# A change to a kernel

A Trainium2 kernel in raw Bass. Each change is traced through the code before it is run; then its result is given, and at the end why.

## The inputs

From the reference program:

~~~python
kernel_name = 'mk_seq_preln_d1_jaxref_r8_57d99f'
~~~

The reference program's inputs, by name, type and shape:

~~~text
L0_attn_x: float32 [16, 512, 128]
L0_attn_wq_w: float32 [128, 128]
L0_attn_wq_b: float32 [128]
L0_attn_wk_w: float32 [128, 128]
L0_attn_wk_b: float32 [128]
L0_attn_wv_w: float32 [128, 128]
L0_attn_wv_b: float32 [128]
L0_attn_wo_w: float32 [128, 128]
L0_attn_wo_b: float32 [128]
L0_ffn_w_gate: float32 [352, 128]
L0_ffn_w_up: float32 [352, 128]
L0_ffn_w_down: float32 [128, 352]
~~~

## The kernel

This version passes the check below.

~~~python
from contextlib import ExitStack
import concourse.bass as bass
from concourse import mybir
F32 = mybir.dt.float32
I32 = mybir.dt.int32
ALU = mybir.AluOpType
ACT = mybir.ActivationFunctionType
AX = mybir.AxisListType
P = 128
FP4_BLOCK = 16
FP4_MAX = 6.0
SCALE_FLOOR = 1e-12
LN_EPS = 1e-5
ROUNDER = 1.5 * 2.0 ** 22
EXPONENT_BITS = 0x7F800000
SHRINK = 1.0 + 2.0 ** -22
def block_kernel(nc, x, wq_w, wq_b, wk_w, wk_b, wv_w, wv_b, wo_w, wo_b, w_gate, w_up, w_down, out):
    B, S, D = x.shape
    H = 2
    DH = D // H
    I = w_gate.shape[0]
    T = S // P
    SLOTS = H * T
    LOGIT_SCALE = float(DH) ** -0.5
    assert D == P and T == 4 and LOGIT_SCALE == 0.125
    CHUNKS = [(c, min(P, I - c)) for c in range(0, I, P)]
    NC = len(CHUNKS)
    XB = S // FP4_BLOCK
    DB = D // FP4_BLOCK
    HB = I // FP4_BLOCK
    WCOLS = 2 * NC * D + I
    WB = WCOLS // FP4_BLOCK
    with ExitStack() as ctx:
        def sb(name, shape, dt=F32):
            return ctx.enter_context(nc.sbuf_tensor(name, shape, dt))
        def bank(name):
            return ctx.enter_context(nc.psum_tensor(name, [P, 512], F32))
        def sem(name):
            return ctx.enter_context(nc.semaphore(name))
        def sems(name, n):
            return [sem(f"{name}{i}") for i in range(n)]
        ident = sb("ident", [P, P])
        ones = sb("ones", [P, P])
        half_power = sb("half_power", [P, T])
        w_raw = sb("w_raw", [P, 4, P])
        wqT = sb("wqT", [P, P])
        wkT = sb("wkT", [P, P])
        wvT = sb("wvT", [P, P])
        woT = sb("woT", [P, P])
        wo_heads = sb("wo_heads", [P, H, P])
        bq = sb("bq", [P, 1])
        bq_scaled = sb("bq_scaled", [P, 1])
        bk = sb("bk", [P, 1])
        bv = sb("bv", [P, 1])
        bo_row = sb("bo_row", [1, P])
        bv_wide = sb("bv_wide", [P, P])
        out_bias = sb("out_bias", [P, P])
        fw = sb("fw", [P, WCOLS])
        fw_v = sb("fw_v", [P, WCOLS])
        fw_m = sb("fw_m", [P, WCOLS])
        fw_amax = sb("fw_amax", [P, WB])
        fw_scale = sb("fw_scale", [P, WB])
        fw_shrunk = sb("fw_shrunk", [P, WB])
        fw_inv = sb("fw_inv", [P, WB])
        gateT = sb("gateT", [P, I])
        upT = sb("upT", [P, I])
        downT = sb("downT", [P, NC, P])
        x_in = sb("x_in", [P, T, D])
        stats1 = sb("stats1", [P, T, 6])
        moments1 = sb("moments1", [P, T, 2])
        neg_mean1 = sb("neg_mean1", [P, T])
        var_eps1 = sb("var_eps1", [P, T])
        rstd1 = sb("rstd1", [P, T])
        x_norm = sb("x_norm", [P, T, D])
        x_normT = sb("x_normT", [P, S])
        q_head = [sb(f"q_head{h}", [P, S]) for h in range(H)]
        kT = sb("kT", [P, S])
        v = sb("v", [P, T, D])
        neg_max = sb("neg_max", [P, SLOTS])
        row_sum = sb("row_sum", [P, SLOTS])
        probs = [sb(f"probs{i}", [P, S]) for i in range(2)]
        probsT = sb("probsT", [P, H, T, S])
        x_bias = sb("x_bias", [P, T, D])
        inv_sum = sb("inv_sum", [P, SLOTS])
        attnT = sb("attnT", [P, S])
        x_mid = sb("x_mid", [P, T, D])
        x_half = sb("x_half", [P, T, D])
        stats2 = sb("stats2", [P, T, 6])
        moments2 = sb("moments2", [P, T, 2])
        neg_mean2 = sb("neg_mean2", [P, T])
        var_eps2 = sb("var_eps2", [P, T])
        rstd2 = sb("rstd2", [P, T])
        u = sb("u", [P, S])
        u_amax = sb("u_amax", [P, XB])
        u_scale = sb("u_scale", [P, XB])
        u_shrunk = sb("u_shrunk", [P, XB])
        u_inv = sb("u_inv", [P, XB])
        u_v = sb("u_v", [P, S])
        u_m = sb("u_m", [P, S])
        uT = sb("uT", [P, S])
        x_res = sb("x_res", [P, S])
        tanh_g = [sb(f"tanh_g{i}", [P, I]) for i in range(2)]
        gated = [sb(f"gated{i}", [P, I]) for i in range(2)]
        hid = [sb(f"hid{i}", [P, I]) for i in range(T)]
        hid_v = [sb(f"hid_v{i}", [P, I]) for i in range(T)]
        hid_m = [sb(f"hid_m{i}", [P, I]) for i in range(T)]
        hid_amax = sb("hid_amax", [P, T, HB])
        hid_scale = sb("hid_scale", [P, T, HB])
        hid_shrunk = sb("hid_shrunk", [P, T, HB])
        hid_inv = sb("hid_inv", [P, T, HB])
        hidT = [sb(f"hidT{i}", [P, NC, P]) for i in range(2)]
        y = sb("y", [P, T, D])
        ps_score = [bank(f"ps_score{i}") for i in range(2)]
        ps_probsT = [bank(f"ps_probsT{i}") for i in range(2)]
        ps_a = bank("ps_a")
        ps_b = bank("ps_b")
        ps_gate = bank("ps_gate")
        ps_up = bank("ps_up")
        ident_zeroed, ident_ready, consts_ready = sem("ident_zeroed"), sem("ident_ready"), sem("consts_ready")
        w_loaded, fw_loaded, fw_cleared = sem("w_loaded"), sem("fw_loaded"), sem("fw_cleared")
        fw_step, w_transposed, w_copied = sem("fw_step"), sem("w_transposed"), sem("w_copied")
        bias_wide, bias_product, setup_done = sem("bias_wide"), sem("bias_product"), sem("setup_done")
        x_loaded = sem("x_loaded")
        stats1_done, moments1_done, terms1_done, rstd1_done = sem("stats1_done"), sem("moments1_done"), sem("terms1_done"), sem("rstd1_done")
        x_norm_done, x_normT_psum, x_normT_done = sem("x_norm_done"), sem("x_normT_psum"), sem("x_normT_done")
        q_psum, k_psum, v_psum = sem("q_psum"), sem("k_psum"), sem("v_psum")
        q_done, k_done, v_done = sem("q_done"), sem("k_done"), sem("v_done")
        score_psum = sems("score_psum", SLOTS)
        max_done = sems("max_done", SLOTS)
        probs_done = sems("probs_done", SLOTS)
        probsT_psum = sems("probsT_psum", SLOTS)
        probsT_done = sems("probsT_done", SLOTS)
        inv_sum_done = sem("inv_sum_done")
        attn_psum, attn_done = sem("attn_psum"), sem("attn_done")
        proj_psum, proj_head0, x_mid_done = sems("proj_psum", 2), sem("proj_head0"), sem("x_mid_done")
        x_bias_done = sem("x_bias_done")
        stats2_done, moments2_done, terms2_done, rstd2_done = sem("stats2_done"), sem("moments2_done"), sem("terms2_done"), sem("rstd2_done")
        u_done, u_amax_done, u_scale_done, u_inv_done = sem("u_done"), sem("u_amax_done"), sem("u_scale_done"), sem("u_inv_done")
        u_v_done, u_bits_done, u_m_done = sem("u_v_done"), sem("u_bits_done"), sem("u_m_done")
        u_sum_done, u_grid_done, u_fp4_done = sem("u_sum_done"), sem("u_grid_done"), sem("u_fp4_done")
        uT_psum, uT_done, x_res_done = sem("uT_psum"), sem("uT_done"), sem("x_res_done")
        gate_psum, up_psum = sems("gate_psum", T), sems("up_psum", T)
        tanh_done, hid_done = sems("tanh_done", T), sems("hid_done", T)
        hid_inv_done = sems("hid_inv_done", T)
        hid_v_done, hid_sum_done = sems("hid_v_done", T), sems("hid_sum_done", T)
        hid_fp4_done = sems("hid_fp4_done", T)
        gated_done, hid_amax_done, hid_scale_done, hid_bits_done = sem("gated_done"), sem("hid_amax_done"), sem("hid_scale_done"), sem("hid_bits_done")
        hid_m_done, hid_grid_done = sem("hid_m_done"), sem("hid_grid_done")
        hidT_psum, hidT_done = sems("hidT_psum", T), sems("hidT_done", T)
        down_psum, y_done, y_stored = sem("down_psum"), sem("y_done"), sem("y_stored")
        def wait(eng, semaphore, n):
            if not (isinstance(n, int) and n <= 0):
                eng.wait_ge(semaphore, n)
        def nth(n, t):
            return T * (n - 1) + t + 1
        def blocks(ap):
            return ap.rearrange("p (b k) -> p b k", k=FP4_BLOCK)
        def per_block(ap, n):
            return ap.unsqueeze(2).to_broadcast([P, n, FP4_BLOCK])
        def steps(eng, step):
            def one(n):
                step(n, prepare=n + 1 < B, attend=n < B, join=0 <= n - 1 < B, feed=0 <= n - 2 < B)
            first, last = 3, B - 1
            for n in range(first):
                one(n)
            with eng.Fori(first, last) as n:
                step(n, prepare=True, attend=True, join=True, feed=True)
            for n in range(last, B + 2):
                one(n)
        block = ctx.enter_context(nc.Block())
        @block.sync
        def _(sp):
            sp.dma_start(x_in[:, :, :], x[0].rearrange("(t p) d -> p t d", p=P)).then_inc(x_loaded, 16)
            for i, w in enumerate((wq_w, wk_w, wv_w, wo_w)):
                sp.dma_start(w_raw[:, i, :], w).then_inc(w_loaded, 16)
            for col, b in ((bq, wq_b), (bk, wk_b), (bv, wv_b)):
                sp.dma_start(col[:, :], b.rearrange("(p a) -> p a", a=1)).then_inc(w_loaded, 16)
            sp.dma_start(bo_row[:, :], wo_b.rearrange("(a n) -> a n", a=1)).then_inc(w_loaded, 16)
            sp.wait_ge(fw_cleared, 1)
            for i, w in enumerate((w_gate, w_up)):
                for c, (r0, rows) in enumerate(CHUNKS):
                    col = (i * NC + c) * D
                    sp.dma_start(fw[0:rows, col:col + D], w[r0:r0 + rows, :]).then_inc(fw_loaded, 16)
            sp.dma_start(fw[:, 2 * NC * D:WCOLS], w_down).then_inc(fw_loaded, 16)
            def step(n, prepare, attend, join, feed):
                if prepare:
                    wait(sp, x_bias_done, n + 1)
                    wait(sp, x_norm_done, n + 1)
                    src = x[n + 1] if isinstance(n, int) else x[bass.ds(n + 1, 1)].rearrange("a s d -> (a s) d")
                    sp.dma_start(x_in[:, :, :], src.rearrange("(t p) d -> p t d", p=P)).then_inc(x_loaded, 16)
                if feed:
                    wait(sp, y_done, n - 1)
                    dst = out[n - 2] if isinstance(n, int) else out[bass.ds(n - 2, 1)].rearrange("a s d -> (a s) d")
                    sp.dma_start(dst.rearrange("(t p) d -> p t d", p=P), y[:, :, :]).then_inc(y_stored, 16)
            steps(sp, step)
            sp.wait_ge(y_stored, 16 * B)
        @block.gpsimd
        def _(pool):
            pool.memset(ident[:, :], 0.0).then_inc(ident_zeroed, 1)
            pool.memset(fw[:, :], 0.0).then_inc(fw_cleared, 1)
            pool.memset(ones[:, :], 1.0).then_inc(consts_ready, 1)
            pool.memset(half_power[:, :], -0.5).then_inc(consts_ready, 1)
            pool.memset(wo_heads[:, :, :], 0.0).then_inc(consts_ready, 1)
            for h in range(H):
                pool.memset(q_head[h][:, :], 0.0).then_inc(consts_ready, 1)
            pool.wait_ge(ident_zeroed, 1)
            pool.affine_select(out=ident[:, :], in_=ident[:, :], compare_op=ALU.not_equal, fill=1.0,
                               base=0, pattern=[[-1, P]], channel_multiplier=1).then_inc(ident_ready, 1)
            def normalise1(n):
                wait(pool, x_normT_psum, n)
                wait(pool, terms1_done, n + 1)
                pool.wait_ge(consts_ready, 2)
                pool.tensor_tensor(rstd1[:, :], var_eps1[:, :], half_power[:, :], ALU.pow).then_inc(rstd1_done, 1)
                pool.wait_ge(consts_ready, 2)
                wait(pool, rstd1_done, n + 1)
                for t in range(T):
                    ins = pool.tensor_scalar(x_norm[:, t, :], x_in[:, t, :], neg_mean1[:, t:t + 1],
                                             rstd1[:, t:t + 1], ALU.add, ALU.mult)
                ins.then_inc(x_norm_done, 1)
            def scale_hidden(n, t):
                if not isinstance(n, int) or n >= 3:
                    wait(pool, hidT_psum[t], n - 2)
                wait(pool, hid_inv_done[t], n - 1)
                pool.tensor_tensor(blocks(hid_v[t][:, :]), blocks(hid[t][:, :]), per_block(hid_inv[:, t, :], HB),
                                   ALU.mult).then_inc(hid_v_done[t], 1)
            def fp4_hidden(n, t):
                wait(pool, hid_sum_done[t], n - 1)
                pool.tensor_tensor(hid_v[t][:, :], hid_v[t][:, :], hid_m[t][:, :], ALU.subtract).then_inc(hid_grid_done, 1)
                wait(pool, hid_grid_done, nth(n - 1, t))
                pool.tensor_tensor(blocks(hid_v[t][:, :]), blocks(hid_v[t][:, :]), per_block(hid_scale[:, t, :], HB),
                                   ALU.mult).then_inc(hid_fp4_done[t], 1)
            normalise1(0)
            def step(n, prepare, attend, join, feed):
                if feed:
                    scale_hidden(n, 0)
                    scale_hidden(n, 1)
                    fp4_hidden(n, 0)
                    scale_hidden(n, 2)
                    fp4_hidden(n, 1)
                if join:
                    wait(pool, terms2_done, n)
                    pool.tensor_tensor(rstd2[:, :], var_eps2[:, :], half_power[:, :], ALU.pow).then_inc(rstd2_done, 1)
                    pool.wait_ge(consts_ready, 2)
                    wait(pool, rstd2_done, n)
                    for t in range(T):
                        ins = pool.tensor_scalar(u[:, t * D:(t + 1) * D], x_mid[:, t, :], neg_mean2[:, t:t + 1],
                                                 rstd2[:, t:t + 1], ALU.add, ALU.mult)
                    ins.then_inc(u_done, 1)
                if attend:
                    if join:
                        wait(pool, x_mid_done, n)
                    if isinstance(n, int) and n == 0:
                        pool.wait_ge(setup_done, 1)
                    pool.tensor_tensor(x_bias[:, :, :], x_in[:, :, :],
                                       out_bias[:, :].unsqueeze(1).to_broadcast([P, T, D]),
                                       ALU.add).then_inc(x_bias_done, 1)
                if feed:
                    scale_hidden(n, 3)
                    fp4_hidden(n, 2)
                if join:
                    wait(pool, u_inv_done, n)
                    pool.tensor_tensor(blocks(u_v[:, :]), blocks(u[:, :]), per_block(u_inv[:, :], XB),
                                       ALU.mult).then_inc(u_v_done, 1)
                if feed:
                    fp4_hidden(n, 3)
                if prepare:
                    normalise1(n + 1)
                if join:
                    wait(pool, u_sum_done, n)
                    pool.tensor_tensor(u_v[:, :], u_v[:, :], u_m[:, :], ALU.subtract).then_inc(u_grid_done, 1)
                    wait(pool, u_grid_done, n)
                    pool.tensor_tensor(blocks(u_v[:, :]), blocks(u_v[:, :]), per_block(u_scale[:, :], XB),
                                       ALU.mult).then_inc(u_fp4_done, 1)
            steps(pool, step)
        @block.scalar
        def _(act):
            def copy_normT(n):
                wait(act, x_normT_psum, n + 1)
                act.activation(x_normT[:, :], ps_a[:, :], ACT.Copy).then_inc(x_normT_done, 1)
            def exp(n, s):
                wait(act, max_done[s], n + 1)
                if s >= 2:
                    wait(act, probsT_psum[s - 2], n + 1)
                else:
                    wait(act, probsT_psum[SLOTS - 2 + s], n)
                act.activation(probs[s % 2][:, :], ps_score[s % 2][:, :], ACT.Exp, bias=neg_max[:, s:s + 1],
                               accum_out=row_sum[:, s:s + 1]).then_inc(probs_done[s], 1)
            def copy_probsT(n, s):
                h, qt = divmod(s, T)
                wait(act, probsT_psum[s], n + 1)
                act.activation(probsT[:, h, :, qt * P:(qt + 1) * P],
                               ps_probsT[s % 2][:, :].rearrange("p (k q) -> p k q", k=T),
                               ACT.Copy).then_inc(probsT_done[s], 1)
            def tanh(n, t):
                wait(act, gate_psum[t], n - 1)
                act.activation(tanh_g[t % 2][:, :], ps_gate[:, 0:I], ACT.Tanh, scale=0.5).then_inc(tanh_done[t], 1)
            def copy_hidT(n, t):
                wait(act, hidT_psum[t], n - 1)
                full = (NC - 1) * P
                act.activation(hidT[t % 2][:, 0:NC - 1, :].rearrange("p c n -> p (c n)"), ps_a[:, 0:full], ACT.Copy)
                act.activation(hidT[t % 2][0:CHUNKS[-1][1], NC - 1, :], ps_a[0:CHUNKS[-1][1], full:full + P],
                               ACT.Copy).then_inc(hidT_done[t], 1)
            copy_normT(0)
            act.wait_ge(w_copied, 6)
            act.wait_ge(consts_ready, 5)
            def step(n, prepare, attend, join, feed):
                if feed:
                    tanh(n, 0)
                if attend:
                    wait(act, q_psum, n + 1)
                    for h in range(H):
                        rows = slice(h * DH, (h + 1) * DH)
                        ins = act.activation(q_head[h][rows, :], ps_b[rows, :], ACT.Identity,
                                             bias=bq_scaled[rows, :], scale=LOGIT_SCALE)
                    ins.then_inc(q_done, 1)
                    wait(act, k_psum, n + 1)
                    act.activation(kT[:, :], ps_a[:, :], ACT.Identity, bias=bk[:, :]).then_inc(k_done, 1)
                if feed:
                    tanh(n, 1)
                if attend:
                    exp(n, 0)
                if join:
                    wait(act, attn_psum, n)
                    act.activation(attnT[:, :], ps_a[:, :], ACT.Copy).then_inc(attn_done, 1)
                if feed:
                    tanh(n, 2)
                if attend:
                    wait(act, v_psum, n + 1)
                    act.activation(v[:, :, :].rearrange("p t d -> p (t d)"), ps_b[:, :], ACT.Copy).then_inc(v_done, 1)
                    exp(n, 1)
                    copy_probsT(n, 0)
                if feed:
                    tanh(n, 3)
                if attend:
                    exp(n, 2)
                    copy_probsT(n, 1)
                if feed:
                    copy_hidT(n, 0)
                if attend:
                    exp(n, 3)
                    copy_probsT(n, 2)
                if feed:
                    copy_hidT(n, 1)
                if attend:
                    exp(n, 4)
                    copy_probsT(n, 3)
                if feed:
                    copy_hidT(n, 2)
                if attend:
                    exp(n, 5)
                    copy_probsT(n, 4)
                if feed:
                    copy_hidT(n, 3)
                if attend:
                    exp(n, 6)
                    copy_probsT(n, 5)
                    exp(n, 7)
                    copy_probsT(n, 6)
                    copy_probsT(n, 7)
                if join:
                    wait(act, uT_psum, n)
                    act.activation(uT[:, :], ps_b[:, :], ACT.Copy).then_inc(uT_done, 1)
                if prepare:
                    copy_normT(n + 1)
            steps(act, step)
        @block.vector
        def _(dve):
            def fp4_scales(amax, scale, shrunk, inv, amax_done, scale_done, inv_done, n, doubled):
                k = 2.0 if doubled else 1.0
                wait(dve, amax_done, n)
                dve.tensor_scalar(shrunk, amax, SHRINK / FP4_MAX, k * SCALE_FLOOR, ALU.mult, ALU.max)
                dve.tensor_scalar(scale, amax, 1.0 / (k * FP4_MAX), SCALE_FLOOR, ALU.mult, ALU.max).then_inc(scale_done, 1)
                wait(dve, scale_done, n)
                dve.reciprocal(inv, shrunk).then_inc(inv_done, 1)
            def fp4_round(value, m, bits_done, m_done, sum_done, n):
                dve.tensor_scalar(m.bitcast(I32), value.bitcast(I32), EXPONENT_BITS, None,
                                  ALU.bitwise_and).then_inc(bits_done, 1)
                wait(dve, bits_done, n)
                dve.tensor_scalar(m, m, ROUNDER, ROUNDER, ALU.mult, ALU.max).then_inc(m_done, 1)
                wait(dve, m_done, n)
                dve.tensor_tensor(value, value, m, ALU.add).then_inc(sum_done, 1)
            dve.wait_ge(w_loaded, 8 * 16)
            dve.tensor_scalar(bq_scaled[:, :], bq[:, :], LOGIT_SCALE, None, ALU.mult).then_inc(w_copied, 1)
            dve.wait_ge(consts_ready, 5)
            dve.tensor_scalar(bv_wide[:, :], ones[:, :], bv[:, 0:1], None, ALU.mult).then_inc(bias_wide, 1)
            dve.wait_ge(w_transposed, 1)
            for i, w in enumerate((wqT, wkT, wvT, woT)):
                dve.tensor_copy(w[:, :], ps_score[0][:, i * P:(i + 1) * P]).then_inc(w_copied, 1)
            for h in range(H):
                rows = slice(h * DH, (h + 1) * DH)
                ins = dve.tensor_copy(wo_heads[rows, h, :], ps_score[0][rows, 3 * P:4 * P])
            ins.then_inc(w_copied, 1)
            dve.wait_ge(bias_product, 1)
            dve.tensor_copy(out_bias[:, :], ps_score[1][:, 0:P]).then_inc(setup_done, 1)
            def statistics1(n):
                wait(dve, x_loaded, 16 * (n + 1))
                for t in range(T):
                    ins = dve.bn_stats(stats1[:, t, :], x_in[:, t, :])
                ins.then_inc(stats1_done, 1)
                dve.wait_ge(x_loaded, 16)
                wait(dve, stats1_done, n + 1)
                for t in range(T):
                    ins = dve.bn_aggr(moments1[:, t, :], stats1[:, t, :])
                ins.then_inc(moments1_done, 1)
                wait(dve, moments1_done, n + 1)
                wait(dve, x_norm_done, n)
                dve.tensor_scalar(neg_mean1[:, :], moments1[:, :, 0], -1.0, None, ALU.mult)
                dve.tensor_scalar(var_eps1[:, :], moments1[:, :, 1], LN_EPS, None, ALU.add).then_inc(terms1_done, 1)
            statistics1(0)
            dve.wait_ge(fw_loaded, (2 * NC + 1) * 16)
            dve.tensor_reduce(fw_amax[:, :], blocks(fw[:, :]), AX.X, ALU.max,
                              apply_absolute_value=True).then_inc(fw_step, 1)
            dve.wait_ge(fw_step, 1)
            dve.tensor_scalar(fw_shrunk[:, :], fw_amax[:, :], SHRINK / FP4_MAX, SCALE_FLOOR, ALU.mult, ALU.max)
            dve.tensor_scalar(fw_scale[:, :], fw_amax[:, :], 1.0 / FP4_MAX, SCALE_FLOOR, ALU.mult, ALU.max).then_inc(fw_step, 1)
            dve.wait_ge(fw_step, 2)
            dve.reciprocal(fw_inv[:, :], fw_shrunk[:, :]).then_inc(fw_step, 1)
            dve.wait_ge(fw_step, 3)
            dve.tensor_tensor(blocks(fw_v[:, :]), blocks(fw[:, :]), per_block(fw_inv[:, :], WB), ALU.mult).then_inc(fw_step, 1)
            dve.wait_ge(fw_step, 4)
            dve.tensor_scalar(fw_m[:, :].bitcast(I32), fw_v[:, :].bitcast(I32), EXPONENT_BITS, None,
                              ALU.bitwise_and).then_inc(fw_step, 1)
            dve.wait_ge(fw_step, 5)
            dve.tensor_scalar(fw_m[:, :], fw_m[:, :], ROUNDER, ROUNDER, ALU.mult, ALU.max).then_inc(fw_step, 1)
            dve.wait_ge(fw_step, 6)
            dve.tensor_tensor(fw_v[:, :], fw_v[:, :], fw_m[:, :], ALU.add).then_inc(fw_step, 1)
            dve.wait_ge(fw_step, 7)
            dve.tensor_tensor(fw_v[:, :], fw_v[:, :], fw_m[:, :], ALU.subtract).then_inc(fw_step, 1)
            dve.wait_ge(fw_step, 8)
            dve.tensor_tensor(blocks(fw_v[:, :]), blocks(fw_v[:, :]), per_block(fw_scale[:, :], WB), ALU.mult).then_inc(fw_step, 1)
            dve.wait_ge(w_transposed, 4)
            dve.tensor_copy(gateT[:, :], ps_gate[:, 0:I])
            dve.tensor_copy(upT[:, :], ps_up[:, 0:I])
            dve.tensor_copy(downT[:, 0:NC - 1, :].rearrange("p c n -> p (c n)"), ps_probsT[0][:, 0:(NC - 1) * P])
            dve.tensor_copy(downT[0:CHUNKS[-1][1], NC - 1, :],
                            ps_probsT[0][0:CHUNKS[-1][1], (NC - 1) * P:NC * P]).then_inc(setup_done, 1)
            def row_max(n, s):
                wait(dve, score_psum[s], n + 1)
                wait(dve, probs_done[s], n)
                dve.tensor_reduce(neg_max[:, s:s + 1], ps_score[s % 2][:, :], AX.X, ALU.max,
                                  negate=True).then_inc(max_done[s], 1)
            def gate(n, t):
                b = t % 2
                wait(dve, tanh_done[t], n - 1)
                dve.scalar_tensor_tensor(gated[b][:, :], tanh_g[b][:, :], 1.0, ps_gate[:, 0:I],
                                         ALU.add, ALU.mult).then_inc(gated_done, 1)
                wait(dve, gated_done, nth(n - 1, t))
                wait(dve, up_psum[t], n - 1)
                dve.tensor_tensor(hid[t][:, :], gated[b][:, :], ps_up[:, 0:I], ALU.mult).then_inc(hid_done[t], 1)
                wait(dve, hid_done[t], n - 1)
                dve.tensor_reduce(hid_amax[:, t, :], blocks(hid[t][:, :]), AX.X, ALU.max,
                                  apply_absolute_value=True).then_inc(hid_amax_done, 1)
                fp4_scales(hid_amax[:, t, :], hid_scale[:, t, :], hid_shrunk[:, t, :], hid_inv[:, t, :],
                           hid_amax_done, hid_scale_done, hid_inv_done[t], nth(n - 1, t), doubled=True)
            def rounder(n, t):
                wait(dve, hid_v_done[t], n - 1)
                fp4_round(hid_v[t][:, :], hid_m[t][:, :], hid_bits_done, hid_m_done, hid_sum_done[t], nth(n - 1, t))
            def step(n, prepare, attend, join, feed):
                if feed:
                    gate(n, 0)
                    gate(n, 1)
                if attend:
                    row_max(n, 0)
                if feed:
                    rounder(n, 0)
                    gate(n, 2)
                if attend:
                    row_max(n, 1)
                if feed:
                    rounder(n, 1)
                if join:
                    for t in range(T):
                        if t % 2 == 0:
                            wait(dve, proj_psum[t // 2], n)
                        bank_ = (ps_b, ps_a)[t // 2]
                        c = (t % 2) * H * D
                        if t == 0:
                            wait(dve, x_bias_done, n)
                        ins = dve.scalar_tensor_tensor(x_half[:, t, :], bank_[:, c:c + D], inv_sum[:, t:t + 1],
                                                       x_bias[:, t, :], ALU.mult, ALU.add)
                    ins.then_inc(proj_head0, 1)
                    wait(dve, proj_head0, n)
                    for t in range(T):
                        bank_ = (ps_b, ps_a)[t // 2]
                        c = (t % 2) * H * D + D
                        ins = dve.scalar_tensor_tensor(x_mid[:, t, :], bank_[:, c:c + D], inv_sum[:, T + t:T + t + 1],
                                                       x_half[:, t, :], ALU.mult, ALU.add)
                    ins.then_inc(x_mid_done, 1)
                    wait(dve, x_mid_done, n)
                    for t in range(T):
                        ins = dve.bn_stats(stats2[:, t, :], x_mid[:, t, :])
                    ins.then_inc(stats2_done, 1)
                    dve.wait_ge(x_loaded, 16)
                    wait(dve, stats2_done, n)
                    for t in range(T):
                        ins = dve.bn_aggr(moments2[:, t, :], stats2[:, t, :])
                    ins.then_inc(moments2_done, 1)
                    wait(dve, moments2_done, n)
                    dve.tensor_scalar(neg_mean2[:, :], moments2[:, :, 0], -1.0, None, ALU.mult)
                    dve.tensor_scalar(var_eps2[:, :], moments2[:, :, 1], LN_EPS, None, ALU.add).then_inc(terms2_done, 1)
                if feed:
                    gate(n, 3)
                if attend:
                    row_max(n, 2)
                if feed:
                    rounder(n, 2)
                if attend:
                    row_max(n, 3)
                if join:
                    wait(dve, u_done, n)
                    dve.tensor_reduce(u_amax[:, :], blocks(u[:, :]), AX.X, ALU.max,
                                      apply_absolute_value=True).then_inc(u_amax_done, 1)
                    fp4_scales(u_amax[:, :], u_scale[:, :], u_shrunk[:, :], u_inv[:, :],
                               u_amax_done, u_scale_done, u_inv_done, n, doubled=False)
                if feed:
                    rounder(n, 3)
                if attend:
                    row_max(n, 4)
                    row_max(n, 5)
                if join:
                    wait(dve, u_v_done, n)
                    fp4_round(u_v[:, :], u_m[:, :], u_bits_done, u_m_done, u_sum_done, n)
                if prepare:
                    statistics1(n + 1)
                if attend:
                    row_max(n, 6)
                    row_max(n, 7)
                    wait(dve, probs_done[SLOTS - 1], n + 1)
                    dve.reciprocal(inv_sum[:, :], row_sum[:, :]).then_inc(inv_sum_done, 1)
                if feed:
                    wait(dve, down_psum, n - 1)
                    if not isinstance(n, int) or n >= 3:
                        wait(dve, y_stored, 16 * (n - 2))
                    dve.tensor_tensor(y[:, :, :].rearrange("p t d -> p (t d)"), ps_b[:, :], x_res[:, :],
                                      ALU.add).then_inc(y_done, 1)
                if join:
                    if feed:
                        wait(dve, y_done, n - 1)
                    dve.tensor_copy(x_res[:, :], x_mid[:, :, :].rearrange("p t d -> p (t d)")).then_inc(x_res_done, 1)
            steps(dve, step)
        @block.tensor
        def _(pe):
            pe.wait_ge(ident_ready, 1)
            pe.wait_ge(w_loaded, 8 * 16)
            for i in range(4):
                ins = pe.transpose(ps_score[0][:, i * P:(i + 1) * P], w_raw[:, i, :], ident[:, :])
            ins.then_inc(w_transposed, 1)
            pe.wait_ge(consts_ready, 1)
            pe.wait_ge(bias_wide, 1)
            pe.wait_ge(w_copied, 5)
            pe.matmul(ps_score[1][:, 0:P], bv_wide[:, :], woT[:, :], start=True, stop=False)
            pe.matmul(ps_score[1][:, 0:P], ones[0:1, :], bo_row[:, :], start=False, stop=True).then_inc(bias_product, 1)
            def transpose_norm(n):
                wait(pe, x_norm_done, n + 1)
                for t in range(T):
                    ins = pe.transpose(ps_a[:, t * P:(t + 1) * P], x_norm[:, t, :], ident[:, :])
                ins.then_inc(x_normT_psum, 1)
            transpose_norm(0)
            pe.wait_ge(fw_step, 9)
            for dst, i in ((ps_gate, 0), (ps_up, 1)):
                for c, (r0, rows) in enumerate(CHUNKS):
                    col = (i * NC + c) * D
                    ins = pe.transpose(dst[:, r0:r0 + rows], fw_v[0:rows, col:col + D], ident[0:rows, 0:rows])
                ins.then_inc(w_transposed, 1)
            for c, (r0, rows) in enumerate(CHUNKS):
                col = 2 * NC * D + r0
                ins = pe.transpose(ps_probsT[0][0:rows, c * P:(c + 1) * P], fw_v[:, col:col + rows], ident[:, :])
            ins.then_inc(w_transposed, 1)
            pe.wait_ge(setup_done, 2)
            pe.wait_ge(w_copied, 6)
            def scores(n, s):
                h, qt = divmod(s, T)
                if s >= 2:
                    wait(pe, probs_done[s - 2], n + 1)
                else:
                    wait(pe, probs_done[SLOTS - 2 + s], n)
                pe.matmul(ps_score[s % 2][:, :], q_head[h][:, qt * P:(qt + 1) * P], kT[:, :],
                          start=True, stop=True).then_inc(score_psum[s], 1)
            def transpose_probs(n, s):
                wait(pe, probs_done[s], n + 1)
                if s >= 2:
                    wait(pe, probsT_done[s - 2], n + 1)
                else:
                    wait(pe, probsT_done[SLOTS - 2 + s], n)
                for k in range(T):
                    ins = pe.transpose(ps_probsT[s % 2][:, k * P:(k + 1) * P], probs[s % 2][:, k * P:(k + 1) * P], ident[:, :])
                ins.then_inc(probsT_psum[s], 1)
            def gate_up(n, t):
                if t >= 1:
                    wait(pe, hid_done[t - 1], n - 1)
                elif not isinstance(n, int) or n >= 3:
                    wait(pe, hid_done[T - 1], n - 2)
                pe.matmul(ps_gate[:, 0:I], uT[:, t * P:(t + 1) * P], gateT[:, :], start=True, stop=True).then_inc(gate_psum[t], 1)
                pe.matmul(ps_up[:, 0:I], uT[:, t * P:(t + 1) * P], upT[:, :], start=True, stop=True).then_inc(up_psum[t], 1)
            def transpose_hidden(n, t):
                wait(pe, hid_fp4_done[t], n - 1)
                if t >= 1:
                    wait(pe, hidT_done[t - 1], n - 1)
                for c, (r0, rows) in enumerate(CHUNKS):
                    ins = pe.transpose(ps_a[0:rows, c * P:(c + 1) * P], hid_v[t][:, r0:r0 + rows], ident[:, :])
                ins.then_inc(hidT_psum[t], 1)
            def down(n, t):
                wait(pe, hidT_done[t], n - 1)
                for c, (r0, rows) in enumerate(CHUNKS):
                    ins = pe.matmul(ps_b[:, t * P:(t + 1) * P], hidT[t % 2][0:rows, c, :], downT[0:rows, c, :],
                                    start=(c == 0), stop=(c == NC - 1))
                if t == T - 1:
                    ins.then_inc(down_psum, 1)
            def step(n, prepare, attend, join, feed):
                if join or feed:
                    wait(pe, uT_done, n - 1)
                if feed:
                    gate_up(n, 0)
                if attend:
                    wait(pe, x_normT_done, n + 1)
                    pe.matmul(ps_b[:, :], wqT[:, :], x_normT[:, :], start=True, stop=True).then_inc(q_psum, 1)
                    pe.matmul(ps_a[:, :], wkT[:, :], x_normT[:, :], start=True, stop=True).then_inc(k_psum, 1)
                if feed:
                    gate_up(n, 1)
                if attend:
                    wait(pe, q_done, n + 1)
                    wait(pe, k_done, n + 1)
                    scores(n, 0)
                if join:
                    wait(pe, probsT_done[SLOTS - 1], n)
                    for k in range(T):
                        for h in range(H):
                            ins = pe.matmul(ps_a[h * DH:(h + 1) * DH, :], v[:, k, h * DH:(h + 1) * DH],
                                            probsT[:, h, k, :], start=(k == 0), stop=(k == T - 1))
                    ins.then_inc(attn_psum, 1)
                if feed:
                    gate_up(n, 2)
                if attend:
                    for t in range(T):
                        ins = pe.matmul(ps_b[:, t * P:(t + 1) * P], x_normT[:, t * P:(t + 1) * P], wvT[:, :],
                                        start=True, stop=True)
                    ins.then_inc(v_psum, 1)
                    scores(n, 1)
                    transpose_probs(n, 0)
                if join:
                    wait(pe, attn_done, n)
                    if attend:
                        wait(pe, v_done, n + 1)
                    for t in range(T):
                        c = (t % 2) * H * D
                        ins = pe.matmul((ps_b, ps_a)[t // 2][:, c:c + H * D], attnT[:, t * P:(t + 1) * P],
                                        wo_heads[:, :, :].rearrange("p h d -> p (h d)"), start=True, stop=True)
                        if t % 2:
                            ins.then_inc(proj_psum[t // 2], 1)
                if feed:
                    gate_up(n, 3)
                if attend:
                    scores(n, 2)
                    transpose_probs(n, 1)
                if feed and join:
                    wait(pe, x_mid_done, n)
                if feed:
                    transpose_hidden(n, 0)
                if attend:
                    scores(n, 3)
                    transpose_probs(n, 2)
                if feed:
                    down(n, 0)
                    transpose_hidden(n, 1)
                if attend:
                    scores(n, 4)
                    transpose_probs(n, 3)
                if feed:
                    down(n, 1)
                    transpose_hidden(n, 2)
                if attend:
                    scores(n, 5)
                    transpose_probs(n, 4)
                if feed:
                    down(n, 2)
                    transpose_hidden(n, 3)
                if attend:
                    scores(n, 6)
                    transpose_probs(n, 5)
                if feed:
                    down(n, 3)
                if attend:
                    scores(n, 7)
                    transpose_probs(n, 6)
                    transpose_probs(n, 7)
                if join:
                    wait(pe, u_fp4_done, n)
                    if feed:
                        wait(pe, y_done, n - 1)
                    else:
                        wait(pe, x_mid_done, n)
                    for t in range(T):
                        ins = pe.transpose(ps_b[:, t * P:(t + 1) * P], u_v[:, t * P:(t + 1) * P], ident[:, :])
                    ins.then_inc(uT_psum, 1)
                if prepare:
                    if feed:
                        wait(pe, hidT_done[T - 1], n - 1)
                    elif join:
                        wait(pe, x_mid_done, n)
                    transpose_norm(n + 1)
            steps(pe, step)
INPUTS = {
    "L0_attn_x": "x", "L0_attn_wq_w": "wq_w", "L0_attn_wq_b": "wq_b", "L0_attn_wk_w": "wk_w", "L0_attn_wk_b": "wk_b",
    "L0_attn_wv_w": "wv_w", "L0_attn_wv_b": "wv_b", "L0_attn_wo_w": "wo_w", "L0_attn_wo_b": "wo_b",
    "L0_ffn_w_gate": "w_gate", "L0_ffn_w_up": "w_up", "L0_ffn_w_down": "w_down",
}
def kernel(**inputs):
    import numpy as np
    import concourse.bacc as bacc
    from concourse.bass_utils import run_bass_kernel_spmd
    nc = bacc.Bacc("TRN2", target_bir_lowering=False, num_devices=1)
    arrays, handles = {}, {}
    for name, short in INPUTS.items():
        a = np.ascontiguousarray(inputs[name])
        arrays[f"in_{short}"] = a
        handles[short] = nc.dram_tensor(f"in_{short}", a.shape, mybir.dt.from_np(a.dtype), kind="ExternalInput").ap()
    out = nc.dram_tensor("out_x", inputs["L0_attn_x"].shape, F32, kind="ExternalOutput").ap()
    block_kernel(nc, out=out, **handles)
    result = run_bass_kernel_spmd(nc, [arrays], core_ids=[0])
    return result.results[0]["out_x"]
~~~

## The check

Each version is built for the chip and then run in the instruction-level simulator with its race detector on. The run must end, and the outputs must be finite and agree with the reference within bounds. A version can fail by a data race, a semaphore race, a deadlock, NaN or inf, wrong values, a read of memory that it has not written, or a refusal by the build. The simulator fills memory that was never written with NaN and refuses most reads of bytes that still belong to an earlier tile. The race detector takes semaphore waits and drains, with what follows from them, as order. Queue order serves between TensorE's matmuls and transposes, except in the row-tile case below; on another engine it does not order a compute instruction's write after an earlier compute instruction's read, whatever the distance. It also counts as data races, when nothing orders them, two engines on one PSUM bank and 32-partition quadrant, reads included; two matmuls from different row tiles of one tiling mode into one bank and quadrant; and two Pool instructions in which different Q7 cores both read or both write the same 16 partitions, the cores being counted from each operand's start partition. A wait on an engine's compute instruction covers its earlier compute instructions. Most reads of SBUF or PSUM bytes last written under another tensor's name are refused, padding included.

## Change 1, to the kernel above

~~~diff
--- before.py
+++ after.py
@@ -300,68 +300,79 @@
                 act.activation(hidT[t % 2][:, 0:NC - 1, :].rearrange("p c n -> p (c n)"), ps_a[:, 0:full], ACT.Copy)
                 act.activation(hidT[t % 2][0:CHUNKS[-1][1], NC - 1, :], ps_a[0:CHUNKS[-1][1], full:full + P],
                                ACT.Copy).then_inc(hidT_done[t], 1)
+            def copy_q(n):
+                wait(act, q_psum, n + 1)
+                for h in range(H):
+                    rows = slice(h * DH, (h + 1) * DH)
+                    ins = act.activation(q_head[h][rows, :], ps_b[rows, :], ACT.Identity,
+                                         bias=bq_scaled[rows, :], scale=LOGIT_SCALE)
+                ins.then_inc(q_done, 1)
+            def copy_k(n):
+                wait(act, k_psum, n + 1)
+                act.activation(kT[:, :], ps_a[:, :], ACT.Identity, bias=bk[:, :]).then_inc(k_done, 1)
             copy_normT(0)
             act.wait_ge(w_copied, 6)
             act.wait_ge(consts_ready, 5)
+            copy_q(0)
+            copy_k(0)
             def step(n, prepare, attend, join, feed):
                 if feed:
                     tanh(n, 0)
-                if attend:
-                    wait(act, q_psum, n + 1)
-                    for h in range(H):
-                        rows = slice(h * DH, (h + 1) * DH)
-                        ins = act.activation(q_head[h][rows, :], ps_b[rows, :], ACT.Identity,
-                                             bias=bq_scaled[rows, :], scale=LOGIT_SCALE)
-                    ins.then_inc(q_done, 1)
-                    wait(act, k_psum, n + 1)
-                    act.activation(kT[:, :], ps_a[:, :], ACT.Identity, bias=bk[:, :]).then_inc(k_done, 1)
-                if feed:
-                    tanh(n, 1)
                 if attend:
                     exp(n, 0)
                 if join:
                     wait(act, attn_psum, n)
                     act.activation(attnT[:, :], ps_a[:, :], ACT.Copy).then_inc(attn_done, 1)
-                if feed:
-                    tanh(n, 2)
+                if attend:
+                    exp(n, 1)
+                if feed:
+                    tanh(n, 1)
                 if attend:
                     wait(act, v_psum, n + 1)
                     act.activation(v[:, :, :].rearrange("p t d -> p (t d)"), ps_b[:, :], ACT.Copy).then_inc(v_done, 1)
-                    exp(n, 1)
                     copy_probsT(n, 0)
+                    exp(n, 2)
+                if feed:
+                    tanh(n, 2)
+                if attend:
+                    copy_probsT(n, 1)
+                    exp(n, 3)
                 if feed:
                     tanh(n, 3)
                 if attend:
-                    exp(n, 2)
-                    copy_probsT(n, 1)
+                    copy_probsT(n, 2)
                 if feed:
                     copy_hidT(n, 0)
                 if attend:
-                    exp(n, 3)
-                    copy_probsT(n, 2)
+                    exp(n, 4)
                 if feed:
                     copy_hidT(n, 1)
                 if attend:
-                    exp(n, 4)
                     copy_probsT(n, 3)
+                    exp(n, 5)
                 if feed:
                     copy_hidT(n, 2)
                 if attend:
-                    exp(n, 5)
                     copy_probsT(n, 4)
+                    exp(n, 6)
                 if feed:
                     copy_hidT(n, 3)
                 if attend:
-                    exp(n, 6)
                     copy_probsT(n, 5)
+                if prepare:
+                    copy_normT(n + 1)
+                if attend:
                     exp(n, 7)
                     copy_probsT(n, 6)
-                    copy_probsT(n, 7)
+                if prepare:
+                    copy_q(n + 1)
                 if join:
                     wait(act, uT_psum, n)
                     act.activation(uT[:, :], ps_b[:, :], ACT.Copy).then_inc(uT_done, 1)
-                if prepare:
-                    copy_normT(n + 1)
+                if attend:
+                    copy_probsT(n, 7)
+                if prepare:
+                    copy_k(n + 1)
             steps(act, step)
         @block.vector
         def _(dve):
@@ -458,16 +469,12 @@
             def step(n, prepare, attend, join, feed):
                 if feed:
                     gate(n, 0)
+                if attend:
+                    row_max(n, 0)
+                    row_max(n, 1)
+                if feed:
+                    rounder(n, 0)
                     gate(n, 1)
-                if attend:
-                    row_max(n, 0)
-                if feed:
-                    rounder(n, 0)
-                    gate(n, 2)
-                if attend:
-                    row_max(n, 1)
-                if feed:
-                    rounder(n, 1)
                 if join:
                     for t in range(T):
                         if t % 2 == 0:
@@ -498,35 +505,37 @@
                     wait(dve, moments2_done, n)
                     dve.tensor_scalar(neg_mean2[:, :], moments2[:, :, 0], -1.0, None, ALU.mult)
                     dve.tensor_scalar(var_eps2[:, :], moments2[:, :, 1], LN_EPS, None, ALU.add).then_inc(terms2_done, 1)
-                if feed:
+                if attend:
+                    row_max(n, 2)
+                if feed:
+                    rounder(n, 1)
+                    gate(n, 2)
+                if attend:
+                    row_max(n, 3)
+                if feed:
+                    rounder(n, 2)
                     gate(n, 3)
                 if attend:
-                    row_max(n, 2)
-                if feed:
-                    rounder(n, 2)
-                if attend:
-                    row_max(n, 3)
+                    row_max(n, 4)
                 if join:
                     wait(dve, u_done, n)
                     dve.tensor_reduce(u_amax[:, :], blocks(u[:, :]), AX.X, ALU.max,
                                       apply_absolute_value=True).then_inc(u_amax_done, 1)
                     fp4_scales(u_amax[:, :], u_scale[:, :], u_shrunk[:, :], u_inv[:, :],
                                u_amax_done, u_scale_done, u_inv_done, n, doubled=False)
+                if attend:
+                    row_max(n, 5)
                 if feed:
                     rounder(n, 3)
-                if attend:
-                    row_max(n, 4)
-                    row_max(n, 5)
+                if prepare:
+                    statistics1(n + 1)
+                if attend:
+                    row_max(n, 6)
                 if join:
                     wait(dve, u_v_done, n)
                     fp4_round(u_v[:, :], u_m[:, :], u_bits_done, u_m_done, u_sum_done, n)
-                if prepare:
-                    statistics1(n + 1)
-                if attend:
-                    row_max(n, 6)
+                if attend:
                     row_max(n, 7)
-                    wait(dve, probs_done[SLOTS - 1], n + 1)
-                    dve.reciprocal(inv_sum[:, :], row_sum[:, :]).then_inc(inv_sum_done, 1)
                 if feed:
                     wait(dve, down_psum, n - 1)
                     if not isinstance(n, int) or n >= 3:
@@ -537,6 +546,9 @@
                     if feed:
                         wait(dve, y_done, n - 1)
                     dve.tensor_copy(x_res[:, :], x_mid[:, :, :].rearrange("p t d -> p (t d)")).then_inc(x_res_done, 1)
+                if attend:
+                    wait(dve, probs_done[SLOTS - 1], n + 1)
+                    dve.reciprocal(inv_sum[:, :], row_sum[:, :]).then_inc(inv_sum_done, 1)
             steps(dve, step)
         @block.tensor
         def _(pe):
@@ -606,17 +618,18 @@
                                     start=(c == 0), stop=(c == NC - 1))
                 if t == T - 1:
                     ins.then_inc(down_psum, 1)
+            def project_q(n):
+                wait(pe, x_normT_done, n + 1)
+                pe.matmul(ps_b[:, :], wqT[:, :], x_normT[:, :], start=True, stop=True).then_inc(q_psum, 1)
+            def project_k(n):
+                wait(pe, x_normT_done, n + 1)
+                pe.matmul(ps_a[:, :], wkT[:, :], x_normT[:, :], start=True, stop=True).then_inc(k_psum, 1)
+            project_q(0)
+            project_k(0)
             def step(n, prepare, attend, join, feed):
-                if join or feed:
+                if feed:
                     wait(pe, uT_done, n - 1)
-                if feed:
                     gate_up(n, 0)
-                if attend:
-                    wait(pe, x_normT_done, n + 1)
-                    pe.matmul(ps_b[:, :], wqT[:, :], x_normT[:, :], start=True, stop=True).then_inc(q_psum, 1)
-                    pe.matmul(ps_a[:, :], wkT[:, :], x_normT[:, :], start=True, stop=True).then_inc(k_psum, 1)
-                if feed:
-                    gate_up(n, 1)
                 if attend:
                     wait(pe, q_done, n + 1)
                     wait(pe, k_done, n + 1)
@@ -628,14 +641,17 @@
                             ins = pe.matmul(ps_a[h * DH:(h + 1) * DH, :], v[:, k, h * DH:(h + 1) * DH],
                                             probsT[:, h, k, :], start=(k == 0), stop=(k == T - 1))
                     ins.then_inc(attn_psum, 1)
-                if feed:
-                    gate_up(n, 2)
-                if attend:
+                if attend:
+                    scores(n, 1)
+                if feed:
+                    gate_up(n, 1)
+                if attend:
+                    if join:
+                        wait(pe, uT_done, n)
                     for t in range(T):
                         ins = pe.matmul(ps_b[:, t * P:(t + 1) * P], x_normT[:, t * P:(t + 1) * P], wvT[:, :],
                                         start=True, stop=True)
                     ins.then_inc(v_psum, 1)
-                    scores(n, 1)
                     transpose_probs(n, 0)
                 if join:
                     wait(pe, attn_done, n)
@@ -647,57 +663,72 @@
                                         wo_heads[:, :, :].rearrange("p h d -> p (h d)"), start=True, stop=True)
                         if t % 2:
                             ins.then_inc(proj_psum[t // 2], 1)
+                if attend:
+                    scores(n, 2)
+                if feed:
+                    gate_up(n, 2)
+                if attend:
+                    transpose_probs(n, 1)
+                    scores(n, 3)
                 if feed:
                     gate_up(n, 3)
                 if attend:
-                    scores(n, 2)
-                    transpose_probs(n, 1)
-                if feed and join:
-                    wait(pe, x_mid_done, n)
-                if feed:
+                    transpose_probs(n, 2)
+                if feed:
+                    if join:
+                        wait(pe, x_mid_done, n)
                     transpose_hidden(n, 0)
                 if attend:
-                    scores(n, 3)
-                    transpose_probs(n, 2)
+                    scores(n, 4)
                 if feed:
                     down(n, 0)
                     transpose_hidden(n, 1)
                 if attend:
-                    scores(n, 4)
                     transpose_probs(n, 3)
+                    scores(n, 5)
                 if feed:
                     down(n, 1)
                     transpose_hidden(n, 2)
                 if attend:
-                    scores(n, 5)
                     transpose_probs(n, 4)
+                    scores(n, 6)
                 if feed:
                     down(n, 2)
                     transpose_hidden(n, 3)
                 if attend:
-                    scores(n, 6)
                     transpose_probs(n, 5)
-                if feed:
-                    down(n, 3)
-                if attend:
-                    scores(n, 7)
-                    transpose_probs(n, 6)
-                    transpose_probs(n, 7)
-                if join:
-                    wait(pe, u_fp4_done, n)
-                    if feed:
-                        wait(pe, y_done, n - 1)
-                    else:
-                        wait(pe, x_mid_done, n)
-                    for t in range(T):
-                        ins = pe.transpose(ps_b[:, t * P:(t + 1) * P], u_v[:, t * P:(t + 1) * P], ident[:, :])
-                    ins.then_inc(uT_psum, 1)
                 if prepare:
                     if feed:
                         wait(pe, hidT_done[T - 1], n - 1)
                     elif join:
                         wait(pe, x_mid_done, n)
+                    else:
+                        wait(pe, k_done, n + 1)
+                        wait(pe, v_done, n + 1)
                     transpose_norm(n + 1)
+                if attend:
+                    scores(n, 7)
+                if feed:
+                    down(n, 3)
+                if attend:
+                    transpose_probs(n, 6)
+                if join:
+                    wait(pe, u_fp4_done, n)
+                    wait(pe, x_mid_done, n)
+                if feed and (prepare or join):
+                    wait(pe, y_done, n - 1)
+                if prepare:
+                    project_q(n + 1)
+                if join:
+                    if prepare:
+                        wait(pe, q_done, n + 2)
+                    for t in range(T):
+                        ins = pe.transpose(ps_b[:, t * P:(t + 1) * P], u_v[:, t * P:(t + 1) * P], ident[:, :])
+                    ins.then_inc(uT_psum, 1)
+                if attend:
+                    transpose_probs(n, 7)
+                if prepare:
+                    project_k(n + 1)
             steps(pe, step)
 INPUTS = {
     "L0_attn_x": "x", "L0_attn_wq_w": "wq_w", "L0_attn_wq_b": "wq_b", "L0_attn_wk_w": "wk_w", "L0_attn_wk_b": "wk_b",
~~~

### Trace

1. Hunks in order.
 - ScalarE prologue: `copy_q`, `copy_k` become helpers. `copy_q(0)`, `copy_k(0)` run before the loop (`q_head`, `kT`, `ps_b`, `ps_a`, `q_done`, `k_done`).
 - ScalarE step: `exp`, `tanh`, `copy_probsT`, `copy_hidT` are re-interleaved. `copy_q(n + 1)` and `copy_k(n + 1)` move into the tail of step n, and `copy_normT(n + 1)`, already there, moves ahead of `exp(n, 7)`.
 - VectorE step: `row_max`, `rounder`, `gate` are re-ordered, `statistics1(n + 1)` goes before `row_max(n, 6)`, and the `inv_sum` reciprocal goes last.
 - TensorE prologue: `project_q(0)`, `project_k(0)`.
 - TensorE step: `if join or feed: wait(pe, uT_done, n - 1)` becomes feed only. A new `if join: wait(pe, uT_done, n)` stands before the V matmuls. `transpose_norm`, `project_q`, the `uT` transposes and `project_k` are re-ordered in the tail with new waits.

2. Prologue. Does `project_k(0)` overwrite `ps_a` before ScalarE has read the normalised transpose? Both helpers hold `wait(pe, x_normT_done, n + 1)`, here 1, which `copy_normT(0)` raises after reading `ps_a`. `ps_b` has no earlier user. The weights are covered by `pe.wait_ge(w_copied, 6)`. On ScalarE, `act.wait_ge(w_copied, 6)` and `act.wait_ge(consts_ready, 5)` still stand before `copy_q(0)`, so `bq_scaled` and the zeroed `q_head` are ready. No new operand kind is introduced.

3. Step 0 (join and feed false, attend and prepare true). The TensorE order is scores 0, scores 1, V, transpose 0, scores 2, transpose 1, scores 3, and so on up to transpose 5, `transpose_norm(1)`, scores 7, transpose 6, `project_q(1)`, transpose 7, `project_k(1)`. ScalarE runs exp 0, exp 1, V copy, copy 0, exp 2, copy 1, exp 3 and so on to exp 6, copy 5, `copy_normT(1)`, exp 7, copy 6, `copy_q(1)`, copy 7, `copy_k(1)`.
 Does any pair cross? Scores 2 needs `probs_done[0]`, raised by the first exp. Exp 2 needs `probsT_psum[0]`, which transpose 0 raises before scores 2. Transpose 7 needs `probsT_done[5]`, which ScalarE raises before `copy_q(1)`. All waits are met in order.

4. Step 0 bank reuse. V overwrites `ps_b` after `wait(pe, q_done, n + 1)`. `transpose_norm(1)` overwrites `ps_a` after the new `wait(pe, k_done, n + 1)`. `project_q(1)` overwrites `ps_b` after `wait(pe, v_done, n + 1)` in that same branch. `project_k(1)` follows `x_normT_done` 2, so the ScalarE read of `ps_a` has finished. `copy_normT(1)` rewrites `x_normT` only after `x_normT_psum` 2; the Trainium skill states that matmuls complete in program order, so the V matmuls have read it. `copy_q(1)` waits for `q_psum` 2, issued after scores 7, and `copy_k(1)` for `k_psum` 2, later still; neither overwrites an operand in use.

5. Step 0 on the other engines. `transpose_norm(1)` needs `x_norm_done` 2, hence `terms1_done` 2 from `statistics1(1)`, hence `x_loaded` 32. SP issues that load after `x_bias_done` 1 and `x_norm_done` 1, which GpSimd reaches with `setup_done` 1. VectorE places `statistics1(1)` after `row_max(0, 5)`, and score 5 precedes `transpose_norm(1)` on TensorE. Its terms are not held by `row_max(0, 6)`. The late reciprocal waits for `probs_done[7]` at 1. Step 0 finishes: `q_done` and `k_done` reach 2, and `uT_done` stays 0 because the `uT` code is under `if join`.

6. Step 1 (join true, feed false, attend true, since `Fori(3, B - 1)` with peeled steps 0 to 2 implies B above 1). TensorE passes `q_done` 2 and `k_done` 2 and issues scores(1, 0) after `probs_done[6]` 1. The attention matmuls into `ps_a` follow `probsT_done[7]` 1; `k_done` 2 covers the previous reader of `ps_a`. Scores(1, 1) follow after `probs_done[7]` 1.
 `row_sum` is rewritten by exp(1, 0) after `max_done[0]` 2, whose increment comes from an instruction after the reciprocal on VectorE, so that read is covered.

7. Next on TensorE in step 1 is
 `if join: wait(pe, uT_done, n)`, which is `uT_done >= 1`. How often has `uT_done` been raised by then? Its one increment is on ScalarE:
 `wait(act, uT_psum, n)` then `act.activation(uT[:, :], ps_b[:, :], ACT.Copy).then_inc(uT_done, 1)`, inside `if join`. Step 0 gives none. The first is step 1's, raising the count to 1, and it needs `uT_psum` 1.
 `uT_psum` is raised only by TensorE's transposes of `u_v` at the tail of step 1, after the V matmuls that are being held. The producer, ScalarE's copy, needs the waiter's own instructions, later in the waiter's queue.

8. Could the count be one higher than supposed? The feed line `wait(pe, uT_done, n - 1)` at step 2 asks for 1, the value after step 1, and the removed line at step 1 asked for 0, which the helper `wait` skips. So step n begins with `uT_done` at n - 1, and the value n is reached only by step n's own copy. The helper skips only `n <= 0`, so the wait of 1 is emitted.
 Could TensorE pass it by reordering? The Trainium skill's TensorE page allows only LDWEIGHTS to be pulled ahead; matmuls stay in program order, and a transpose is a matmul.

9. The rest of the stall. ScalarE does exp(1, 0), the `attnT` copy and exp(1, 1), then stops at `v_psum` 2, ahead of its `uT` copy. VectorE does `row_max(1, 0)` and `row_max(1, 1)`, then stops at `proj_psum[0]` 1. GpSimd stops at `terms2_done` 1, and SP at `x_bias_done` 2. Each traces back to TensorE's wait, so nothing can release it.

10. Remaining tail places, briefly. In the steady state `project_q(n + 1)` follows `y_done` and `x_mid_done`, and the `uT` transposes follow `q_done` n + 2, with `copy_q(n + 1)` ahead of the `uT` copy on ScalarE. That order agrees. These steps are never reached.

11. Weighing. Steps 2 to 6 show no unordered access before the stall. The wait for `uT_done` 1 in step 1 has as its sole producer ScalarE's `uT` copy, which needs TensorE instructions behind that wait in TensorE's own queue, on every schedule. The forecast is a deadlock in step 1, before any output is stored.

Verdict before the run: it deadlocks (chance of passing: 2 in 100).

### Result

The version deadlocked.

~~~text
DeadlockException: Deadlock detected!
simulate(): machine quiescent with 24 timeline(s) still parked — deadlock:
  Core 0: ACT waits for PE, PE waits for ACT.
  The program has branches, so an instruction said to be still to come may never run.
  Core 0: ACT is stuck at I-483 (Activation, kernel.py:332): v_psum (Sem122) is 1 and must be >= 2. PE I-1768 (Matmult, kernel.py:652) would add 1, but comes 3 instructions after I-1765, where PE is stuck; 3 more instructions would add to it.
  Core 0: PE is stuck at I-1765 (Matmult, kernel.py:652): uT_done (Sem189) is 0 and must be >= 1. ACT I-522 (Activation, kernel.py:371) would add 1, but comes 23 instructions after I-483, where ACT is stuck; 4 more instructions would add to it.
~~~

## Trying a fix

Step 7 found it: PE at I-1765 is held by `wait(pe, uT_done, n)`, 0 of 1. That increment, ACT I-522, lies behind I-483, whose `v_psum` 2 needs held I-1768. Protecting `ps_b` needs only the previous step's copy, count `n - 1`.

~~~diff
--- before.py
+++ after.py
@@ -648,5 +648,5 @@
                 if attend:
                     if join:
-                        wait(pe, uT_done, n)
+                        wait(pe, uT_done, n - 1)
                     for t in range(T):
                         ins = pe.matmul(ps_b[:, t * P:(t + 1) * P], x_normT[:, t * P:(t + 1) * P], wvT[:, :],
~~~

Step 1 now asks for 0, which the helper skips; step 0 wrote no `uT` transpose, and `q_done` 2 covers the last `ps_b` reader. From step 2 the count matches the feed wait, so `ps_b` stays protected. The risk is a fault hidden in steps 1 onward. Traced there, `row_max`, `exp`, `gate` and tail waits form no cycle, and the shared banks have ordered readers. Passing is likely. Chance of passing: 88 in 100.

The patched version passed the check.

The run confirms that the corrected count ends the deadlock and that the version passes; it was not run on a chip. The patch cures the fault and gives up no overlap: the helper skips the wait at step 1, and from step 2 the feed wait has already asked for the same count, so the line adds no order. The code shows no other place to mend, and no run tested any other hunk alone.

## Why change 1 failed

The rule that decides the case, that a wait is met only by increments that can run before it, comes from the code and the message. Before the change, `if join or feed: wait(pe, uT_done, n - 1)` protected `ps_b` by asking only for the previous step's copy. A chip would hang too (not run): the semaphore wait is in the program, and the Trainium skill's TensorE page keeps matmuls in program order.

The trace in hindsight. Step 7 decided it by counting the increments of `uT_done` and placing what its only producer needs behind the waiter. Step 8 closed the doubt over an off-by-one count and the doubt over TensorE reordering. The message confirms step 9 for ScalarE and TensorE; the stops of VectorE, GpSimd and SP there follow from the code but are not printed in the message. Step 10's later steps were not reached in the failing run; in the patched version they ran and passed.

To carry over. When a wait in a software pipeline is moved or its count is changed, count the increments that can run before it, the first step where it is active included, and check that none of those it needs depends, directly or through other engines, on an instruction behind the wait on the waiter's own queue.
